# A change to a kernel

A Trainium2 kernel in raw Bass. Each change is traced through the code before it is run; then its result is given, and at the end why.

## The inputs

From the reference program:

~~~python
kernel_name = 'mk_decoder_postln_d1_seqx_r2_d1cd95'
~~~

The reference program's inputs, by name, type and shape:

~~~text
x: float32 [4, 1024, 512]
ctx_1024: float32 [4, 1024, 512]
L0_attn_wq: float32 [512, 1024]
L0_attn_wk: float32 [512, 1024]
L0_attn_wv: float32 [512, 1024]
L0_attn_wo: float32 [1024, 512]
L0_attn_rel_emb: float32 [32, 16]
L0_xattn_Wq: float32 [512, 512]
L0_xattn_bq: float32 [512]
L0_xattn_Wk: float32 [512, 512]
L0_xattn_bk: float32 [512]
L0_xattn_Wv: float32 [512, 512]
L0_xattn_bv: float32 [512]
L0_xattn_Er: float32 [1024, 32]
L0_ffn_Wg: float32 [512, 16]
L0_ffn_bg: float32 [16]
L0_ffn_w1: float32 [16, 512, 512]
L0_ffn_b1: float32 [16, 1]
L0_ffn_w2: float32 [16, 512, 512]
L0_ffn_b2: float32 [16, 1]
L0_ffn_w3: float32 [16, 512, 512]
L0_ffn_b3: float32 [16, 1]
~~~

## The kernel

This version passes the check below. Parts that the changes do not touch are left out, as marked.

~~~python
from contextlib import ExitStack
import numpy as np
import concourse.bass as bass
from concourse import mybir
F32 = mybir.dt.float32
F32R = mybir.dt.float32r
U32 = mybir.dt.uint32
ALU = mybir.AluOpType
ACT = mybir.ActivationFunctionType
AX = mybir.AxisListType
P = 128
S, D = 1024, 512
DC = D // P
ST = S // P
HALF = 512
HEADS = 16
DKV = 64
PAIRS = HEADS // 2
INNER = HEADS * DKV
IC = INNER // P
BUCKETS = 32
LINE = 2 * S
TOEP = 2 * S - P
DH = 32
QUADS = HEADS * DH // P
HPQ = P // DH
TP = 2 * ST
QG = 2 * P
PARTS = 12
WEIGHED = (0, 16, 24, 32)
TABLE_PARTS = {3: [(S + 3 * P, TOEP)], 6: [(S, S + 3 * P)], 7: [(S - P, S), (0, S - P)]}
GROUPS = P // DH
KB = S // DH
XT = HPQ * ST
XV = QUADS * ST
CHUNKS = [(t, n) for t in range(ST) for n in range(0, P * (t + 1), HALF)]
# ... lines 37 to 39 left out
UNITS = [(qd, t, hs) for qd in range(QUADS) for t in range(ST)
         for hs in ([(0, 1, 2, 3)] if t < ST // 2 else [(0, 1), (2, 3)])]
NU = len(UNITS)
FIRST = [sum(len(u[2]) for u in UNITS[:i]) for i in range(NU + 1)]
TURNS = [-(-len(hs) * (t + 1) // 4) for _, t, hs in UNITS]
TURN0 = [sum(TURNS[:i]) for i in range(NU + 1)]
LAST = [max(i for i, u in enumerate(UNITS) if u[:2] == (v // ST, v % ST)) for v in range(XV)]
XSCALE = float(DH) ** -0.5
E, TOPK = 16, 128
EPS = 1e-5
BIG = 3.0e38
EXTRA = 2
WXN = 3 * DC * P + EXTRA
def decoder_layer(nc, x, xT, cT, wqkv, wo, rel, onehot, wx, bv, erT, wg, bg, w1, b1, w2, b2, w3, b3,
                  row_base, ident_in, out):
    B = out.shape[0]
    ROWS = B * E
    with ExitStack() as ctx:
# ... lines 58 to 61 left out
        skew_d = dram("skew_d", [XV, HPQ * P * S])
        x2_d = dram("x2_d", [B * S, D])
        y_d = dram("y_d", [B * S, D])
        logit_d = dram("logit_d", [B, E, S])
        def sem(name):
            return ctx.enter_context(nc.semaphore(name))
# ... lines 68 to 74 stand in the diff
        const_loaded = sem("const_loaded")
        line_made = sem("line_made")
        line_copied = sem("line_copied")
# ... lines 78 to 80 left out
        logits_stored = sem("logits_stored")
# ... lines 82 to 88 left out
        table_loaded = [sem("table_a_loaded"), sem("table_b_loaded")]
        table_rest_loaded = [sem("table_a_rest_loaded"), sem("table_b_rest_loaded")]
        xt_free = sem("xt_free")
        w_free = sem("w_free")
        wqk_free = sem("wqk_free")
        ct_free = sem("ct_free")
        table_free = [sem("table_a_free"), sem("table_b_free")]
# ... lines 96 to 107 left out
        scores_ready = sem("scores_ready")
# ... lines 109 to 117 left out
        slot_read = sem("slot_read")
        q_ready = sem("q_ready")
        k_ready = sem("k_ready")
        probs_scaled = sem("probs_scaled")
        y_added = sem("y_added")
        probs_ready = sem("probs_ready")
# ... lines 124 to 127 left out
        logits_copied = sem("logits_copied")
        max_ready = sem("max_ready")
        sums_inverted = sem("sums_inverted")
# ... lines 131 to 138 left out
        ot_scaled = sem("ot_scaled")
# ... lines 140 to 144 left out
        logits_out = sem("logits_out")
        dve_self = sem("dve_self")
        def sbp(name, shape, dt=F32):
# ... lines 148 to 154 stand in the diff
        base_sb = sbp("base_sb", [B * E, 1])
        stats = sbp("stats", [P, ST, 6])
        mv = sbp("mv", [P, ST, 2])
        veps = sbp("veps", [P, ST])
        root = sbp("root", [P, ST])
        inv = sbp("inv", [P, ST])
        rstd = sbp("rstd", [P, ST])
# ... lines 162 to 164 left out
        xt = sb("xt", [P, DC, S])
        xr = sb("xr", [P, ST, D])
        wct = sb("wct", [P, DC * S])
# ... lines 168 to 171 left out
        table = [sb("table_a", [P, TOEP]), sb("table_b", [P, TOEP])]
        xall = sb("xall", [P, 3 * QUADS, S])
        xk, xq = xall[:, 0:QUADS, :], xall[:, QUADS:2 * QUADS, :]
        xv = xall[:, 2 * QUADS:3 * QUADS, :].rearrange("p q (t n) -> p q t n", t=ST)
        sc_all = sb("sc", [P, 4, S])
        sc = [sc_all[:, i, :] for i in range(4)]
        nmax = sb("nmax", [P, 4])
        pts = sb("pts", [P, 4, ST, QG])
        psums = sb("psums", [P, 4])
        pinv = sb("pinv", [P, 4])
        big = sb("big", [P, IC, S])
        qf = [xall[:, 9, :], xall[:, 11, :]]
        kf = [xall[:, 0, :], big[:, 7, :]]
        vt = xall[:, 10, :].rearrange("p (t n) -> p t n", t=ST)
        ptf = [pts[:, :, :, :].rearrange("p a c n -> p (a c n)"), xall[:, 1:9, :].rearrange("p a n -> p (a n)")]
        relb = [pts[:, 0:2, :, :].rearrange("p a c n -> p (a c n)").rearrange("p (h n) -> p h n", h=HPQ),
                wct[:, :].rearrange("p (h n) -> p h n", h=HPQ), big[:, 4:8, :]]
        ct = pts[:, 2:4, :, :].rearrange("p a c n -> p (a c n)").rearrange("p (c n) -> p c n", c=DC)
        wx_sb = [w_all[:, :], table[0][:, 0:WXN], table[1][:, 0:WXN],
# ... lines 191 to 193 left out
        skw = [big[:, 2 * i:2 * i + 2, :].rearrange("p a n -> p (a n)") for i in range(4)]
        scx = [sc_all[:, 2 * i:2 * i + 2, :].rearrange("p a n -> p (a n)") for i in range(2)]
        xmax = sb("xmax", [P, HPQ * XV])
        xsum = sb("xsum", [P, HPQ * XV])
        xinv = sb("xinv", [P, HPQ * XV])
        x2t = wct[:, :].rearrange("p (c n) -> p c n", c=DC)
        ot_sb = wct[:, 0:2 * P].rearrange("p (i n) -> p i n", i=2)
        o_part = wct[:, 2 * P:6 * P].rearrange("p (i n) -> p i n", i=4)
# ... lines 202 to 208 stand in the diff
        line_sb = big[0:HEADS, 2:4, :].rearrange("p a n -> p (a n)").rearrange("p (c n) -> p c n", c=4)
        block = attn.enter_context(nc.Block())
        def width(t):
            return P * (t + 1)
        def span(u, i):
            w = S if len(UNITS[u][2]) == 2 else HALF
            return slice(w * i, w * i + width(UNITS[u][1]))
# ... lines 216 to 219 left out
        def probs_t(h, t, first, last):
            return ptf[h].rearrange("p (b t i) -> p b t i", b=KB, t=ST)[:, first:last, t, :]
        SCORES = psum[:, 0:4, :].rearrange("p a n -> p (a n)")
# ... lines 223 to 234 stand in the diff
            def load_xt(i):
                sp.dma_start(xt[:, :, :], xT[bass.ds(i, 1), :, :].rearrange("a p n -> (a p) n")
                             .rearrange("p (c n) -> p c n", c=DC)).then_inc(xt_loaded, 16)
            def load_wqk(hp):
                sp.dma_start(w_all[:, 0:2 * DC * P], wqkv[hp, :, 0:2 * DC * P]).then_inc(wqk_loaded, 16)
            def load_wv(hp):
                sp.dma_start(w_all[:, 2 * DC * P:3 * DC * P], wqkv[hp, :, 2 * DC * P:3 * DC * P]
                             ).then_inc(wv_loaded, 16)
            def spread_v():
                sp.wait_ge(v_copied, 1)
                sp.sem_inc(v_copied, -1)
                for c in range(GROUPS):
                    for a in range(GROUPS):
                        sp.dma_start(v_all[DH * a:DH * a + DH, ST * c:ST * c + ST, :], vt[DH * c:DH * c + DH, :, :]
                                     ).then_inc(v_spread, 16)
            def load_table(hp, i, tiles=tuple(TABLE_PARTS)):
                base = rows_d[2 * hp + i].rearrange("p n -> (p n)")
                skewed = base[P - 1:P - 1 + P * (LINE - 1)].rearrange("(p n) -> p n", n=LINE - 1)
                for t in tiles:
                    for lo, hi in TABLE_PARTS[t]:
                        loaded = table_loaded[i] if lo else table_rest_loaded[i]
                        sp.dma_start(table[i][:, lo:hi], skewed[:, lo:hi]).then_inc(loaded, 16)
# ... lines 257 to 260 left out
            load_wv(0)
            sp.wait_ge(rows_stored[0], 16 * 2)
            for i in range(2):
# ... lines 264 to 270 stand in the diff
                def next_wqk(hp):
                    sp.wait_ge(wqk_free, 1)
                    sp.sem_inc(wqk_free, -1)
                    load_wqk(hp)
                def next_table(hp, t):
                    for i in range(2):
                        sp.wait_ge(table_free[i], 1)
                        sp.sem_inc(table_free[i], -1)
                        load_table(hp, i, (t,))
                for hp in range(PAIRS - 1):
                    next_wqk(hp + 1)
                    if hp == 0:
                        sp.wait_ge(rows_stored[1], 16 * (HEADS - 2))
                    next_table(hp + 1, 3)
                    spread_v()
                    load_wv(hp + 1)
                    next_table(hp + 1, 6)
                    next_table(hp + 1, 7)
                spread_v()
                sp.dma_start(wo_sb, wo.rearrange("(c p) n -> p c n", p=P)).then_inc(wo_loaded, 16)
                def load_wx(qd, free=None, uses=1):
                    if free is not None:
# ... lines 293 to 296 left out
                load_wx(1, table_free[0], len(TABLE_PARTS))
                load_wx(2, table_free[1], len(TABLE_PARTS))
                sp.wait_ge(ct_free, 1)
                sp.dma_start(ct, cT[bass.ds(b, 1), :, :].rearrange("a p n -> (a p) n")
                             .rearrange("p (c n) -> p c n", c=DC)).then_inc(ct_loaded, 16)
                load_wx(3, ct_free)
                def load_skewed(u):
                    qd, t, heads = UNITS[u]
                    v, w, nh = qd * ST + t, width(t), len(heads)
                    if u >= 4:
                        sp.wait_ge(max_ready, FIRST[u - 3])
# ... lines 308 to 312 left out
                for v in range(XV):
# ... lines 314 to 317 left out
                    sp.dma_start(skew_d[v, 0:HPQ * P * w].rearrange("(h p n) -> p h n", h=HPQ, p=P),
# ... lines 319 to 322 left out
                for i in (1, 2):
                    sp.wait_ge(rel_stored[i], 16 * len(range(i, XV, 3)))
                def load_swapped(qd):
                    for a, rows in enumerate((xq, xk)):
                        for lo, hi in ((0, DKV), (DKV, 0)):
                            sp.dma_start(swapped[lo:lo + DKV, qd % 3, a, :], rows[hi:hi + DKV, qd, HALF:S]
                                         ).then_inc(swap_loaded[qd % 3], 16)
                load_swapped(0)
                for u in range(2, NU):
# ... lines 332 to 334 left out
                    if u == NU // 2:
# ... lines 336 to 345 left out
                    if u in (12, 14):
                        sp.wait_ge(table_free[u // 14], 1)
                        sp.sem_inc(table_free[u // 14], -1)
# ... lines 349 to 351 left out
                for i in range(3):
                    sp.sem_inc(rel_stored[i], -16 * len(range(i, XV, 3)))
                def store_rows(dst):
                    sp.dma_start(dst[bass.ds(b * S, S), :].rearrange("(t p) d -> p t d", p=P), xr[:, :, :]
                                 ).then_inc(x2_stored, 16)
# ... lines 357 to 371 stand in the diff
                for dst, src in CONSTS:
                    pool.dma_start(dst, src).then_inc(const_loaded, 16)
            with pool.Fori(0, B) as b:
                with pool.Fori(0, PAIRS):
                    for k in range(TP):
                        pool.wait_ge(sums_inverted, k + 1)
                        pool.tensor_scalar(sc[k % 4][:, :], sc[k % 4][:, :], pinv[:, k % 4:k % 4 + 1], 1.0,
                                           ALU.mult, ALU.mult).then_inc(probs_scaled, 1)
                    pool.sem_inc(sums_inverted, -TP)
                def mask_future(u):
                    _, t, heads = UNITS[u]
                    pool.wait_ge(skew_loaded[u % 4], 16 * (u // 4 + 1))
                    near = skw[u % 4].rearrange("p (h n) -> p h n", h=len(heads))[:, :, P * t:P * t + P]
                    pool.affine_select(out=near, in_=near, compare_op=ALU.is_ge, fill=-BIG, base=0,
                                       pattern=[[0, len(heads)], [-1, P]], channel_multiplier=1
                                       ).then_inc(masked, 1)
                def add_output(v):
                    pool.wait_ge(ot_scaled, v + 1)
                    cols = xr[:, v % ST, P * (v // ST):P * (v // ST) + P]
                    pool.tensor_tensor(cols, o_part[:, v % 4, :], cols, ALU.add).then_inc(x_added, 1)
                for u in range(NU + 6):
                    if u < NU:
                        mask_future(u)
                    for v in range(XV):
                        if LAST[v] + 5 == u:
                            add_output(v)
                for i in range(4):
                    pool.sem_inc(skew_loaded[i], -16 * (NU // 4))
        @block.scalar
        def _(act):
            def exp_tile(k, tile, least, total, release=None):
                act.wait_ge(max_ready, k + 1)
                if release is not None:
                    act.sem_inc(release, 1)
                act.activation(tile, tile, ACT.Exp, bias=least, scale=-1.0, accum_out=total
                               ).then_inc(probs_ready, 1)
            def root_of_variance():
# ... lines 409 to 419 stand in the diff
            def copy_q():
                act.wait_ge(q_projected, 1)
                act.sem_inc(q_projected, -1)
                act.copy(qf[0], SLOT[0]).then_inc(q_ready, 1)
            act.wait_ge(line_copied, 1)
            act.dma_start(lines_d, line_sb.rearrange("h c n -> h (c n)")).then_inc(line_stored, 16)
# ... lines 426 to 432 stand in the diff
                    act.sem_inc(o_ready, -1)
                    act.sem_inc(part_weighed, 1)
                    act.copy(big[:, hp, :].rearrange("p (t a i) -> p a t i", t=ST, a=GROUPS),
                             OSUM.rearrange("p a (t i) -> p a t i", t=ST)).then_inc(o_taken, 1)
# ... lines 437 to 449 stand in the diff
                        copy_part(m, vt[:, 2 * m:2 * m + 2, :].rearrange("p m d -> p (m d)"))
                    def copy_qk(i):
# ... lines 452 to 460 stand in the diff
                    exponentials(3)
                    copy_v(1)
                    copy_v(2)
                    exponentials(4)
                    copy_v(3)
                    copy_qk(0)
                    exponentials(5)
                    copy_qk(1)
                    copy_qk(2)
                    exponentials(6)
                    copy_qk(3)
                    copy_qk(4)
                    exponentials(7)
                    for i in range(5, 8):
                        copy_qk(i)
                    act.sem_inc(max_ready, -TP)
                    act.sem_inc(part_projected, -(PARTS if more else 4))
                for hp in range(PAIRS):
                    soften(hp)
                store_o(PAIRS - 1)
                def copy_block(r):
                    a, qd = BLOCKS[r]
                    act.wait_ge(block_for_act, sum(ON_ACT[:r + 1]))
                    act.activation((xq, xk)[a][:, qd, :], SLOT[r % 2], ACT.Identity,
                                   bias=wx_sb[qd][:, WXN - 2 + a:WXN - 1 + a]).then_inc(block_by_act, 1)
                def copy_rel(qd, j):
                    t, n = CHUNKS[j]
                    v, m = qd * ST + t, min(HALF, width(t) - n)
# ... lines 489 to 491 left out
                    act.copy(relb[v % 3][:, 0:2, n:n + m], psum[:, 4:6, 0:m]).then_inc(rel_by_act, 1)
                root_of_variance()
                copy_block(0)
                even_transposes(xt)
                copy_block(2)
                for qd in range(QUADS):
                    for j in range(NCH):
                        copy_rel(qd, j)
                        r = block_end(NCH * qd + j)
                        if r is not None and ON_ACT[r]:
# ... lines 502 to 504 left out
                def copy_xturned(u, g):
                    _, t, heads = UNITS[u]
                    m, v = TURN0[u] + g, UNITS[u][0] * ST + t
# ... lines 508 to 514 left out
                def xexp(u, i):
                    k = FIRST[u] + i
                    exp_tile(k, scx[u % 2][:, span(u, i)], xmax[:, k:k + 1], xsum[:, k:k + 1])
                act.wait_ge(rel_stored[0], 16 * len(range(0, XV, 3)))
                for u in range(NU + 4):
                    for v in range(XV):
                        if LAST[v] + 3 == u:
                            copy_ot(v)
                    for part in range(2):
                        if 1 <= u < NU + 1:
                            half = -(-TURNS[u - 1] // 2)
                            for g in (range(half), range(half, TURNS[u - 1]))[part]:
                                if (TURN0[u - 1] + g) % 2 == 0:
                                    copy_xturned(u - 1, g)
                        if u < NU:
                            nh = len(UNITS[u][2]) // 2
                            for i in range(nh * part, nh * part + nh):
                                xexp(u, i)
                act.sem_inc(max_ready, -FIRST[NU])
                act.sem_inc(pt_for_act, -((TURN0[NU] + 1) // 2))
# ... lines 535 to 541 stand in the diff
                ins.then_inc(dve_self, 1)
                dve.wait_ge(dve_self, 1)
                dve.sem_inc(dve_self, -1)
            def normalize_rows():
                for t in range(ST):
                    ins = dve.bn_aggr(mv[:, t, :], stats[:, t, :])
                done(ins)
                dve.tensor_scalar(veps[:, :], mv[:, :, 1], EPS, None, ALU.add).then_inc(var_ready, 1)
                dve.wait_ge(root_ready, 1)
                dve.sem_inc(root_ready, -1)
                done(dve.reciprocal(inv[:, :], root[:, :]))
                done(dve.tensor_tensor(inv[:, :], inv[:, :], veps[:, :], ALU.mult))
                done(dve.tensor_tensor(root[:, :], root[:, :], inv[:, :], ALU.add))
                done(dve.tensor_scalar(root[:, :], root[:, :], 0.5, None, ALU.mult))
                done(dve.reciprocal(rstd[:, :], root[:, :]))
# ... lines 557 to 564 stand in the diff
                dve.sem_inc(pt_for_dve, -(ST // 2))
            def copy_k():
# ... lines 567 to 595 stand in the diff
                    dve.wait_ge(probs_scaled, k + 1)
                    if t < 2:
                        dve.wait_ge(part_weighed, WEIGHED.index(last))
# ... lines 599 to 615 stand in the diff
                    turn(1, 1, 0, WEIGHED[2])
# ... lines 617 to 622 stand in the diff
                        for h in range(2):
                            dve.wait_ge(probs_turned, 2 * (t - 2) + h + 1)
                            add_bias(t, h)
                        invert_sum(t, 0)
                        if t > 2:
                            turn(t - 1, 1)
                        invert_sum(t, 1)
                    turn(ST - 1, 0)
                    dve.wait_ge(probs_turned, TP - 1)
                    turn(ST - 1, 1)
                    dve.sem_inc(part_weighed, -3)
# ... lines 634 to 640 stand in the diff
                for t in range(ST):
                    dve.wait_ge(y_ready, t + 1)
                    done(dve.tensor_tensor(xr[:, t, :], SLOT[t % 2][:, 0:D], xr[:, t, :], ALU.add))
                    dve.sem_inc(y_added, 1)
                    ins = dve.bn_stats(stats[:, t, :], xr[:, t, :])
                done(ins)
                dve.sem_inc(y_ready, -ST)
                normalize_rows()
                odd_transposes(xt)
                dve.wait_ge(const_loaded, NCONST)
                def copy_block(r):
                    a, qd = BLOCKS[r]
                    dve.wait_ge(block_for_dve, r + 1 - sum(ON_ACT[:r + 1]))
                    if a == 1:
                        dve.tensor_scalar(xk[:, qd, :], SLOT[r % 2], wx_sb[qd][:, WXN - 1:WXN], None, ALU.add
                                          ).then_inc(block_by_dve, 1)
                    else:
                        bias = bv_sb[:, P * qd:P * qd + P].rearrange("p (a n) -> p a n", a=1).to_broadcast([P, ST, P])
                        dve.tensor_tensor(xv[:, qd, :, :], SLOT[r % 2].rearrange("p (t n) -> p t n", t=ST), bias,
                                          ALU.add).then_inc(block_by_dve, 1)
                def copy_rel(qd, j):
                    t, n = CHUNKS[j]
                    v, m = qd * ST + t, min(HALF, width(t) - n)
# ... lines 664 to 666 left out
                    dve.tensor_copy(relb[v % 3][:, 2:4, n:n + m], psum[:, 6:8, 0:m]).then_inc(rel_by_dve, 1)
                copy_block(1)
                for qd in range(QUADS):
                    for j in range(NCH):
                        copy_rel(qd, j)
                        r = block_end(NCH * qd + j)
                        if r is not None and not ON_ACT[r]:
# ... lines 674 to 676 left out
                def add_relative(u, i):
                    k = FIRST[u] + i
                    at = span(u, i)
                    dve.wait_ge(scores_ready, k + 1)
                    dve.wait_ge(masked, u + 1)
                    dve.tensor_tensor_reduce(scx[u % 2][:, at], SCORES[:, at], skw[u % 4][:, at], -XSCALE, BIG,
                                             ALU.add, ALU.min, xmax[:, k:k + 1]).then_inc(max_ready, 1)
                def copy_xturned(u, g):
                    _, t, heads = UNITS[u]
                    m, v = TURN0[u] + g, UNITS[u][0] * ST + t
# ... lines 687 to 690 left out
                def invert_xsums(v):
                    dve.wait_ge(probs_ready, FIRST[LAST[v] + 1])
                    dve.reciprocal(xinv[:, HPQ * v:HPQ * v + HPQ], xsum[:, HPQ * v:HPQ * v + HPQ]
                                   ).then_inc(xsums_inverted, 1)
                def scale_output(v):
# ... lines 696 to 699 left out
                    scale = xinv[:, HPQ * v:HPQ * v + HPQ].rearrange("p (h a) -> p h a", a=1).to_broadcast([P, HPQ, DH])
                    dve.tensor_tensor(o_part[:, v % 4, :].rearrange("p (h d) -> p h d", h=HPQ),
                                      OTURNED.rearrange("p (h d) -> p h d", h=HPQ), scale, ALU.mult
                                      ).then_inc(ot_scaled, 1)
                dve.wait_ge(rel_stored[0], 16 * len(range(0, XV, 3)))
                def row_stats(t):
                    dve.wait_ge(x_added, XV - ST + t + 1)
                    dve.bn_stats(stats[:, t, :], xr[:, t, :])
                for u in range(NU + 7):
# ... lines 709 to 719 stand in the diff
                                if (TURN0[u - 1] + g) % 2 == 1:
                                    copy_xturned(u - 1, g)
                        if part == 0:
                            for v in range(XV):
# ... lines 724 to 727 left out
                done(dve.drain())
                dve.sem_inc(x_added, -XV)
                dve.sem_inc(scores_ready, -FIRST[NU])
                dve.sem_inc(masked, -NU)
                dve.sem_inc(pt_for_dve, -(TURN0[NU] // 2))
                dve.sem_inc(ot_turned, -XV)
                dve.sem_inc(xsums_inverted, -XV)
                normalize_rows()
# ... lines 736 to 748 stand in the diff
        def _(pe):
            def transpose_rows(between=None):
                for t in range(ST):
                    pe.wait_ge(norm_ready, t + 1)
                    if t >= 2:
                        pe.wait_ge(pt_by_dve if t % 2 else pt_by_act, t // 2)
                    for c in range(DC):
                        mm = pe.transpose(PT[t % 2][:, P * c:P * c + P], xr[:, t, P * c:P * c + P], ident[:, :])
                    mm.then_inc(pt_for_dve if t % 2 else pt_for_act, 1)
                    if between is not None:
                        between(t)
                pe.wait_ge(pt_by_act, ST // 2)
                pe.wait_ge(pt_by_dve, ST // 2)
                pe.sem_inc(pt_by_act, -(ST // 2))
                pe.sem_inc(pt_by_dve, -(ST // 2))
                pe.sem_inc(norm_ready, -ST)
            pe.wait_ge(first_loaded, 16 * len(FIRST_CONSTS))
            for c in range(4):
                mm = pe.matmul(psum[0:HEADS, 4 + c, :], rel_sb, onehot_sb[:, c, :], start=True, stop=True)
            mm.then_inc(line_made, 1)
            def project_next():
                pe.wait_ge(xt_loaded, 16)
                pe.sem_inc(xt_loaded, -16)
                project_qk(0)
                project_qk(1)
            def project_qk(a):
                if a == 0:
                    pe.wait_ge(wqk_loaded, 16)
                    pe.sem_inc(wqk_loaded, -16)
                for n in range(2):
                    for c in range(DC):
# ... lines 780 to 786 stand in the diff
                        pe.wait_ge(wv_loaded, 16)
                        pe.sem_inc(wv_loaded, -16)
                    for c in range(DC):
# ... lines 790 to 793 left out
                def project_next_part(i):
# ... lines 795 to 797 left out
                        pe.sem_inc(wqk_loaded, -16)
                    pe.wait_ge(part_taken, i + 1)
                    for c in range(DC):
# ... lines 801 to 815 stand in the diff
                        pe.sem_inc(v_spread, -16 * GROUPS * GROUPS)
                        pe.wait_ge(probs_turned, TP)
                        pe.sem_inc(probs_turned, -TP)
                    for b in range(WEIGHED[part], WEIGHED[part + 1]):
                        for h in range(2):
                            for a in range(GROUPS):
                                rows = slice(DH * a, DH * a + DH)
                                mm = pe.matmul(OSUM[HEAD[h], a, :], v_all[rows, ST * (b % GROUPS) + b // GROUPS, HEAD[h]],
                                               ptf[h][rows, QG * b:QG * b + QG], start=(b == 0), stop=(b == KB - 1))
                    mm.then_inc((part_weighed, part_weighed, o_ready)[part], 1)
                def attend(which, first=False, more=True):
                    def fill(vs, parts=()):
                        for m in vs:
                            project_v(m)
                        if more:
# ... lines 831 to 837 stand in the diff
                            pe.sem_inc(wqk_free, 1)
                    fill((0, 1, 2))
                    score(3, which)
                    fill((3, 4, 5))
                    score(4, which)
                    fill((6, 7), (0,))
                    score(5, which)
# ... lines 845 to 847 left out
                    score(6, which)
                    fill((), (3, 4))
                    score(7, which)
                    fill((), (5, 6, 7))
                    pe.wait_ge(slot_read, TP)
                    pe.sem_inc(slot_read, -TP)
                    if more:
                        pe.wait_ge(part_taken, 9)
                        score(0, 1 - which)
                    pe.wait_ge(part_taken, PARTS if more else 4)
                    pe.sem_inc(part_taken, -(PARTS if more else 4))
                    weigh(0)
                    if more:
# ... lines 861 to 873 stand in the diff
                    attend(0)
                    attend(1)
                attend(0)
# ... lines 877 to 882 left out
                for t in range(ST):
                    if t >= 2:
                        pe.wait_ge(y_added, t - 1)
                    for c in range(IC):
                        mm = pe.matmul(SLOT[t % 2][:, 0:D], big[:, c, P * t:P * t + P], wo_sb[:, c, :],
# ... lines 888 to 892 left out
                def project_part(r, part):
                    a, qd = BLOCKS[r]
                    if part == 0:
# ... lines 896 to 900 left out
                    if a < 2:
                        n = part // 2
                        for c in range(2 * (part % 2), 2 * (part % 2) + 2):
                            mm = pe.matmul(psum[:, 2 * (r % 2) + n, :], wxw[qd][:, a, c, :],
                                           (xt, ct)[a][:, c, HALF * n:HALF * n + HALF], start=(c == 0),
                                           stop=(c == DC - 1))
                    else:
                        for t in range(2 * part, 2 * part + 2):
                            mm = project_xv(r, t)
                    if part == 3:
# ... lines 911 to 960 left out
                def xscore(u):
# ... lines 962 to 965 left out
                    if u >= 1:
                        pe.wait_ge(max_ready, FIRST[u])
                    for n in range(0, w, HALF):
                        m = min(HALF, w - n)
                        for i, h in enumerate(heads):
                            at = span(u, i).start + n
                            if n == 0:
                                rows = slice(DH * h, DH * h + DH)
                                q, k = xq[rows, qd, P * t:P * t + P], xk[rows, qd, 0:m]
                            else:
                                rows = slice(DH * (h ^ 2), DH * (h ^ 2) + DH)
# ... lines 977 to 979 left out
                            if n + m == w:
                                mm.then_inc(scores_ready, 1)
                def xturn(u, g):
# ... lines 983 to 986 left out
                    for i in range(4 * g, min(4 * g + 4, len(heads) * (t + 1))):
                        if i % (t + 1) == 0 or i == 4 * g:
                            pe.wait_ge(probs_ready, FIRST[u] + i // (t + 1) + 1)
# ... lines 990 to 993 left out
                def xweigh(v):
                    qd, t = v // ST, v % ST
                    if v >= 1:
                        pe.wait_ge(ot_scaled, v)
                    pe.wait_ge(pt_by_act, (TURN0[LAST[v] + 1] + 1) // 2)
                    pe.wait_ge(pt_by_dve, TURN0[LAST[v] + 1] // 2)
                    for c in range(t + 1):
                        for h in range(HPQ):
                            at = P * (h * (t + 1) + c)
                            mm = pe.matmul(OT[DH * h:DH * h + DH, :], xv[:, qd, c, DH * h:DH * h + DH],
# ... lines 1004 to 1008 left out
                for u in range(NU + 4):
                    if u < NU:
                        xscore(u)
                    for part in range(2):
                        if 1 <= u < NU + 1:
                            half = -(-TURNS[u - 1] // 2)
                            for g in (range(half), range(half, TURNS[u - 1]))[part]:
                                xturn(u - 1, g)
                        for v in range(XV):
                            if part == 0 and LAST[v] + 3 == u:
                                turn_back(v)
                            if part == 1 and LAST[v] + 2 == u:
                                xweigh(v)
                pe.sem_inc(pt_by_act, -((TURN0[NU] + 1) // 2))
                pe.sem_inc(pt_by_dve, -(TURN0[NU] // 2))
# ... lines 1024 to 1042 stand in the diff
            return ffn.enter_context(nc.sbuf_tensor(name, shape, dt))
        pr = sf("pr", [ROWS, S])
        left = [sf("left0", [ROWS, S]), sf("left1", [ROWS, S])]
# ... lines 1046 to 1051 left out
        vals = sf("vals", [P, B, E])
        rows = sf("rows", [P, B, E + 1], U32)
# ... lines 1054 to 1066 left out
        BANK = [psum[:, i, :] for i in range(8)]
# ... lines 1068 to 1101 left out
        def _(sp):
            sp.dma_start(pr[:, :], logit_d.rearrange("b e n -> (b e) n")).then_inc(lg_loaded, 16)
# ... lines 1104 to 1123 left out
        def _(pool):
# ... lines 1125 to 1136 left out
            with pool.Fori(0, E) as e:
# ... lines 1138 to 1145 left out
                for b in range(B):
                    pool.indirect_dma_start(y_d, bass.IndirectOffsetOnAxis(ap=idx_s[:, b:b + 1], axis=0),
                                            oute[:, b, :], None, compute_op=ALU.add).then_inc(scattered[b], 16)
# ... lines 1149 to 1151 left out
            for b in range(B):
                pool.wait_ge(gathered[b], 16 * (E + 1))
# ... lines 1154 to 1171 left out
        def _(dve):
            def done(ins):
                ins.then_inc(dve_self, 1)
                dve.wait_ge(dve_self, 1)
                dve.sem_inc(dve_self, -1)
# ... lines 1177 to 1191 left out
            dve.tensor_scalar(row_no[:, :], top_at[:, :], base_sb[:, 0:1], None, ALU.add).then_inc(picked, 1)
# ... lines 1193 to 1203 left out
            with dve.Fori(0, E) as e:
                for layer in range(2):
                    for c in range(DC):
                        dve.wait_ge(hid_full, DC * layer + c + 1)
                        src = BANK[4 * (1 - layer) + c][:, 0:NT]
                        dve.tensor_scalar(hid[layer][:, c, :], src, (bias1, bias2)[layer][:, bass.ds(e, 1)], 0.0,
                                          ALU.add, ALU.max).then_inc(hid_ready, 1)
# ... lines 1211 to 1213 left out
                for b in range(B):
# ... lines 1215 to 1217 left out
                    dve.tensor_scalar(oute[:, b, :], BANK[4 + b], bias3[:, bass.ds(e, 1)],
                                      vals[:, b, bass.ds(e, 1)], ALU.add, ALU.mult).then_inc(y_taken, 1)
                dve.sem_inc(y_full, -B)
                done(dve.drain())
                dve.sem_inc(oute_ready, 1)
            for b in range(B):
                f, i = fin[b % 2], b % 2
                dve.wait_ge(fin_loaded[i], 16 * (b // 2 + 1))
                for t in range(ST):
                    ins = dve.bn_stats(fstats[:, i, t, :], f[:, t, :])
                done(ins)
                for t in range(ST):
                    ins = dve.bn_aggr(fmv[:, i, t, :], fstats[:, i, t, :])
                done(ins)
                dve.tensor_scalar(fve[:, i, :], fmv[:, i, :, 1], EPS, None, ALU.add).then_inc(fin_var, 1)
# ... lines 1233 to 1239 left out
                for t in range(ST):
                    ins = dve.tensor_scalar(f[:, t, :], f[:, t, :], fmv[:, i, t, 0:1], finv[:, i, t:t + 1],
# ... lines 1242 to 1342 left out
~~~

## The check

Each version is built for the chip and then run in the instruction-level simulator with its race detector on. The run must end, and the outputs must be finite and agree with the reference within bounds. A version can fail by a data race, a semaphore race, a deadlock, NaN or inf, wrong values, a read of memory that it has not written, or a refusal by the build. The simulator fills memory that was never written with NaN and refuses most reads of bytes that still belong to an earlier tile. The race detector takes semaphore waits and drains, with what follows from them, as order. Queue order serves between TensorE's matmuls and transposes, except in the row-tile case below; on another engine it does not order a compute instruction's write after an earlier compute instruction's read, whatever the distance. It also counts as data races, when nothing orders them, two engines on one PSUM bank and 32-partition quadrant, reads included; two matmuls from different row tiles of one tiling mode into one bank and quadrant; and two Pool instructions in which different Q7 cores both read or both write the same 16 partitions, the cores being counted from each operand's start partition. A wait on an engine's compute instruction covers its earlier compute instructions. Most reads of SBUF or PSUM bytes last written under another tensor's name are refused, padding included.

## Change 1, to the kernel above

~~~diff
--- before.py
+++ after.py
@@ -68,7 +68,7 @@
         psum = ctx.enter_context(nc.psum_tensor("psum", [P, 8, HALF], F32))
         SLOT = [psum[:, 0:2, :].rearrange("p a n -> p (a n)"), psum[:, 2:4, :].rearrange("p a n -> p (a n)")]
         PT = [psum[:, 4, :], psum[:, 5, :]]
-        OB = [psum[:, 6, :], psum[:, 7, :]]
+        LOGITS = psum[:, 7, 0:2 * P]
         TURN = [psum[:, 4, :], psum[:, 5, :], psum[:, 6, :]]
         OSUM = psum[:, 4:8, 0:2 * P]
         SPARE = [psum[:, 4 + i, 2 * P:4 * P] for i in range(4)]
@@ -148,7 +148,7 @@
             return ctx.enter_context(nc.sbuf_tensor(name, shape, dt))
         ident = sbp("ident", [P, P])
         wg_sb = sbp("wg_sb", [P, DC, E])
-        bg_sb = sbp("bg_sb", [E, 1])
+        bg_sb = sbp("bg_sb", [P, 1])
         bias1 = sbp("bias1", [P, E])
         bias2 = sbp("bias2", [P, E])
         bias3 = sbp("bias3", [P, E])
@@ -202,7 +202,7 @@
         swapped = wct[:, S:4 * S].rearrange("p (i a n) -> p i a n", i=3, a=2)
         er_sb = sb("er_sb", [P, S])
         bv_sb = sb("bv_sb", [P, D])
-        lg = sc[1][0:E, :]
+        lg = big[:, 5, 0:QG]
         HEAD = (slice(0, DKV), slice(DKV, P))
         rel_sb = sc[0][0:BUCKETS, 0:HEADS]
         onehot_sb = big[0:BUCKETS, 0:2, :].rearrange("p a n -> p (a n)").rearrange("p (c n) -> p c n", c=4)
@@ -223,12 +223,12 @@
         OT, OTURNED = psum[:, 7, 0:P], psum[:, 7, P:2 * P]
         FIRST_CONSTS = [(rel_sb, rel), (onehot_sb, onehot.rearrange("b (c n) -> b c n", c=4)), (ident[:, :], ident_in)]
         CONSTS = [(wg_sb[:, :, :], wg.rearrange("(c p) e -> p c e", p=P)),
-                  (bg_sb[:, :], bg.rearrange("(e a) -> e a", a=1)),
                   (bias1[:, :], b1.rearrange("e a -> a e").to_broadcast([P, E])),
                   (bias2[:, :], b2.rearrange("e a -> a e").to_broadcast([P, E])),
                   (bias3[:, :], b3.rearrange("e a -> a e").to_broadcast([P, E])),
                   (base_sb[:, :], row_base), (bv_sb[:, :], bv.rearrange("(a d) -> a d", a=1).to_broadcast([P, D]))] + \
-                 [(er_sb[DH * i:DH * i + DH, :], erT) for i in range(HPQ)]
+                 [(er_sb[DH * i:DH * i + DH, :], erT) for i in range(HPQ)] + \
+                 [(bg_sb[E * i:E * i + E, :], bg.rearrange("(e a) -> e a", a=1)) for i in range(P // E)]
         NCONST = 16 * len(CONSTS)
         @block.sync
         def _(sp):
@@ -264,7 +264,7 @@
                 load_table(0, i)
             for h in range(2, HEADS):
                 sp.dma_start(rows_d[h], lines_d[h:h + 1, :].to_broadcast([P, LINE])).then_inc(rows_stored[1], 16)
-            sp.sem_inc(logits_stored, 16)
+            sp.sem_inc(logits_stored, 16 * GROUPS)
             with sp.Fori(0, B) as b:
                 sp.dma_start(xr[:, :, :], x[bass.ds(b, 1), :, :].rearrange("a (t p) d -> p (a t) d", p=P)
                              ).then_inc(xr_loaded, 16)
@@ -357,15 +357,13 @@
                 store_rows(x2_d)
                 sp.wait_ge(logits_out, 1)
                 sp.sem_inc(logits_out, -1)
-                sp.dma_start(logit_d[bass.ds(b, 1), :, :].rearrange("a e n -> (a e) n"), lg
-                             ).then_inc(logits_stored, 16)
+                for g in range(GROUPS):
+                    sp.dma_start(logit_d[bass.ds(b, 1), :, QG * g:QG * g + QG].rearrange("a e n -> (a e) n"),
+                                 lg[DH * g:DH * g + E, :]).then_inc(logits_stored, 16)
                 store_rows(y_d)
                 sp.wait_ge(x2_stored, 32)
                 sp.sem_inc(x2_stored, -32)
-            sp.wait_ge(logits_stored, 16)
-            for i in range(2):
-                sp.wait_ge(table_loaded[i], 48)
-                sp.wait_ge(table_rest_loaded[i], 16)
+            sp.wait_ge(logits_stored, 16 * GROUPS)
         @block.gpsimd
         def _(pool):
             with nc.allow_non_contiguous_dma(reason="small constants"):
@@ -409,11 +407,13 @@
                 act.wait_ge(var_ready, 1)
                 act.sem_inc(var_ready, -1)
                 act.activation(root[:, :], veps[:, :], ACT.Sqrt).then_inc(root_ready, 1)
-            def even_transposes(rows):
+            def even_transposes(rows, between=None):
                 for t in range(0, ST, 2):
                     act.wait_ge(pt_for_act, t // 2 + 1)
                     act.copy(rows[:, :, P * t:P * t + P], PT[0].rearrange("p (c n) -> p c n", c=DC)
                              ).then_inc(pt_by_act, 1)
+                    if between is not None:
+                        between(t)
                 act.sem_inc(pt_for_act, -(ST // 2))
             act.wait_ge(line_made, 1)
             act.copy(line_sb, psum[0:HEADS, 4:8, :]).then_inc(line_copied, 1)
@@ -426,7 +426,18 @@
             act.wait_ge(line_stored, 16)
             for h in range(2):
                 act.dma_start(rows_d[h], lines_d[h:h + 1, :].to_broadcast([P, LINE])).then_inc(rows_stored[0], 16)
+            def exponential(t, h):
+                k = 2 * t + h
+                exp_tile(k, sc[k % 4][:, :], nmax[:, k % 4:k % 4 + 1], psums[:, k % 4:k % 4 + 1],
+                         release=slot_read)
+                if t in TABLE_PARTS:
+                    act.sem_inc(table_free[h], 1)
+            def exponentials(t):
+                exponential(t, 0)
+                exponential(t, 1)
             copy_q()
+            exponentials(0)
+            exponentials(1)
             with act.Fori(0, B):
                 def store_o(hp):
                     act.wait_ge(o_ready, 1)
@@ -437,13 +448,6 @@
                 def copy_part(i, out):
                     act.wait_ge(part_projected, i + 1)
                     act.copy(out, SPARE[i % 4]).then_inc(part_taken, 1)
-                def exponentials(t):
-                    for h in range(2):
-                        k = 2 * t + h
-                        exp_tile(k, sc[k % 4][:, :], nmax[:, k % 4:k % 4 + 1], psums[:, k % 4:k % 4 + 1],
-                                 release=slot_read)
-                        if t in TABLE_PARTS:
-                            act.sem_inc(table_free[h], 1)
                 def soften(hp):
                     more = hp < PAIRS - 1
                     def copy_v(m):
@@ -452,9 +456,12 @@
                         if more:
                             buf = (kf, qf)[i // 4][1 - hp % 2]
                             copy_part(4 + i, buf[:, QG * (i % 4):QG * (i % 4) + QG])
-                    exponentials(0)
-                    exponentials(1)
                     if hp > 0:
+                        exponentials(0)
+                        exponentials(1)
+                        if hp - 1 == 5:
+                            act.wait_ge(logits_stored, 16 * GROUPS)
+                            act.sem_inc(logits_stored, -16 * GROUPS)
                         store_o(hp - 1)
                     exponentials(2)
                     copy_v(0)
@@ -535,7 +542,7 @@
                 act.sem_inc(ot_ready, -XV)
                 root_of_variance()
                 copy_q()
-                even_transposes(x2t)
+                even_transposes(x2t, lambda t: exponential(t // 4, t // 2 % 2))
         @block.vector
         def _(dve):
             def done(ins):
@@ -557,8 +564,10 @@
                 for t in range(ST):
                     dve.tensor_scalar(xr[:, t, :], xr[:, t, :], mv[:, t, 0:1], rstd[:, t:t + 1],
                                       ALU.subtract, ALU.mult).then_inc(norm_ready, 1)
-            def odd_transposes(rows):
+            def odd_transposes(rows, between=None):
                 for t in range(1, ST, 2):
+                    if between is not None:
+                        between(t)
                     dve.wait_ge(pt_for_dve, t // 2 + 1)
                     dve.tensor_copy(rows[:, :, P * t:P * t + P], PT[1].rearrange("p (c n) -> p c n", c=DC)
                                     ).then_inc(pt_by_dve, 1)
@@ -567,29 +576,34 @@
                 dve.wait_ge(k_projected, 1)
                 dve.sem_inc(k_projected, -1)
                 dve.tensor_copy(kf[0], SLOT[1]).then_inc(k_ready, 1)
+            def add_bias(t, h):
+                k = 2 * t + h
+                if t == 0:
+                    dve.wait_ge(table_loaded[h], 48)
+                    dve.sem_inc(table_loaded[h], -48)
+                if t == 1:
+                    dve.wait_ge(table_rest_loaded[h], 16)
+                    dve.sem_inc(table_rest_loaded[h], -16)
+                dve.wait_ge(scores_ready, k + 1)
+                off = P * (ST - 1 - t)
+                dve.tensor_tensor_reduce(sc[k % 4][:, :], SLOT[h], table[h][:, off:off + S], -1.0,
+                                         BIG, ALU.add, ALU.min, nmax[:, k % 4:k % 4 + 1]
+                                         ).then_inc(max_ready, 1)
+            def invert_sum(t, h):
+                k = 2 * t + h
+                dve.wait_ge(probs_ready, k + 1)
+                dve.reciprocal(pinv[:, k % 4:k % 4 + 1], psums[:, k % 4:k % 4 + 1]
+                               ).then_inc(sums_inverted, 1)
+            def open_pair(t):
+                add_bias(t, 0)
+                add_bias(t, 1)
+                invert_sum(t, 0)
+                invert_sum(t, 1)
             dve.sem_inc(part_weighed, 3)
             copy_k()
+            open_pair(0)
+            open_pair(1)
             with dve.Fori(0, B):
-                dve.wait_ge(logits_stored, 16)
-                dve.sem_inc(logits_stored, -16)
-                def add_bias(t, h):
-                    k = 2 * t + h
-                    if t == 0:
-                        dve.wait_ge(table_loaded[h], 48)
-                        dve.sem_inc(table_loaded[h], -48)
-                    if t == 1:
-                        dve.wait_ge(table_rest_loaded[h], 16)
-                        dve.sem_inc(table_rest_loaded[h], -16)
-                    dve.wait_ge(scores_ready, k + 1)
-                    off = P * (ST - 1 - t)
-                    dve.tensor_tensor_reduce(sc[k % 4][:, :], SLOT[h], table[h][:, off:off + S], -1.0,
-                                             BIG, ALU.add, ALU.min, nmax[:, k % 4:k % 4 + 1]
-                                             ).then_inc(max_ready, 1)
-                def invert_sum(t, h):
-                    k = 2 * t + h
-                    dve.wait_ge(probs_ready, k + 1)
-                    dve.reciprocal(pinv[:, k % 4:k % 4 + 1], psums[:, k % 4:k % 4 + 1]
-                                   ).then_inc(sums_inverted, 1)
                 def turn(t, h, first=0, last=KB):
                     k = 2 * t + h
                     tile = sc[k % 4][:, :].rearrange("p (b i) -> p b i", b=KB)
@@ -599,17 +613,11 @@
                     ins = dve.transpose(probs_t(h, t, first, last), tile[:, first:last, :])
                     if last == KB:
                         ins.then_inc(probs_turned, 1)
-                def add_biases():
-                    add_bias(0, 0)
-                    add_bias(0, 1)
-                    invert_sum(0, 0)
-                    invert_sum(0, 1)
+                def cross_border():
+                    open_pair(0)
                     turn(0, 0, 0, WEIGHED[1])
                     turn(0, 1, 0, WEIGHED[1])
-                    add_bias(1, 0)
-                    add_bias(1, 1)
-                    invert_sum(1, 0)
-                    invert_sum(1, 1)
+                    open_pair(1)
                     turn(0, 0, WEIGHED[1], WEIGHED[2])
                     turn(0, 1, WEIGHED[1], WEIGHED[2])
                     turn(1, 0, 0, WEIGHED[2])
@@ -617,6 +625,7 @@
                     for t in range(2):
                         for h in range(2):
                             turn(t, h, WEIGHED[2], KB)
+                def add_biases():
                     for t in range(2, ST):
                         if t > 2:
                             turn(t - 1, 0)
@@ -634,7 +643,12 @@
                     dve.sem_inc(scores_ready, -TP)
                     dve.sem_inc(probs_ready, -TP)
                     dve.sem_inc(probs_scaled, -TP)
-                with dve.Fori(0, PAIRS):
+                for t in range(2):
+                    for h in range(2):
+                        turn(t, h)
+                add_biases()
+                with dve.Fori(0, PAIRS - 1):
+                    cross_border()
                     add_biases()
                 dve.wait_ge(xr_loaded, 16)
                 dve.sem_inc(xr_loaded, -16)
@@ -709,11 +723,10 @@
                     for t in range(ST):
                         if LAST[XV - ST + t] + 7 == u:
                             row_stats(t)
+                    if u < NU:
+                        for i in range(len(UNITS[u][2])):
+                            add_relative(u, i)
                     for part in range(2):
-                        if u < NU:
-                            nh = len(UNITS[u][2]) // 2
-                            for i in range(nh * part, nh * part + nh):
-                                add_relative(u, i)
                         if 1 <= u < NU + 1:
                             half = -(-TURNS[u - 1] // 2)
                             for g in (range(half), range(half, TURNS[u - 1]))[part]:
@@ -736,13 +749,13 @@
                 done(dve.drain())
                 dve.sem_inc(x2_ready, 1)
                 copy_k()
-                odd_transposes(x2t)
+                odd_transposes(x2t, lambda t: add_bias(t // 4, t // 2 % 2))
+                for t in range(2):
+                    for h in range(2):
+                        invert_sum(t, h)
                 dve.wait_ge(logits_ready, 1)
                 dve.sem_inc(logits_ready, -1)
-                for n in range(2):
-                    ins = dve.tensor_scalar(lg[:, HALF * n:HALF * n + HALF], OB[n][0:E, :], bg_sb[:, 0:1], None,
-                                            ALU.add)
-                done(ins)
+                done(dve.tensor_scalar(lg, LOGITS, bg_sb[:, 0:1], None, ALU.add))
                 dve.sem_inc(logits_copied, 1)
                 dve.sem_inc(logits_out, 1)
         @block.tensor
@@ -780,7 +793,26 @@
                         mm = pe.matmul(psum[:, 2 * a + n, :], w_sb[:, a, c, :],
                                        xt[:, c, HALF * n:HALF * n + HALF], start=(c == 0), stop=(c == DC - 1))
                 mm.then_inc((q_projected, k_projected)[a], 1)
-            project_next()
+            def score(t, which):
+                if t >= 1:
+                    pe.wait_ge(slot_read, 2 * t)
+                for n in range(2):
+                    for h in range(2):
+                        mm = pe.matmul(psum[:, 2 * h + n, :], qf[which][HEAD[h], P * t:P * t + P],
+                                       kf[which][HEAD[h], HALF * n:HALF * n + HALF], start=True, stop=True)
+                        if n == 1:
+                            mm.then_inc(scores_ready, 1)
+            def open_self():
+                project_next()
+                pe.wait_ge(q_ready, 1)
+                pe.sem_inc(q_ready, -1)
+                pe.wait_ge(k_ready, 1)
+                pe.sem_inc(k_ready, -1)
+                pe.sem_inc(wqk_free, 1)
+                score(0, 0)
+            open_self()
+            score(1, 0)
+            pe.sem_inc(logits_copied, 1)
             with pe.Fori(0, B):
                 def project_v(m):
                     if m == 0:
@@ -801,15 +833,6 @@
                         mm = pe.matmul(SPARE[m], w_sb[:, a, c, :], xt[:, c, QG * m:QG * m + QG],
                                        start=(c == 0), stop=(c == DC - 1))
                     mm.then_inc(part_projected, 1)
-                def score(t, which):
-                    if t >= 1:
-                        pe.wait_ge(slot_read, 2 * t)
-                    for n in range(2):
-                        for h in range(2):
-                            mm = pe.matmul(psum[:, 2 * h + n, :], qf[which][HEAD[h], P * t:P * t + P],
-                                           kf[which][HEAD[h], HALF * n:HALF * n + HALF], start=True, stop=True)
-                            if n == 1:
-                                mm.then_inc(scores_ready, 1)
                 def weigh(part):
                     if part == 0:
                         pe.wait_ge(v_spread, 16 * GROUPS * GROUPS)
@@ -831,7 +854,10 @@
                             for i in parts:
                                 project_next_part(i)
                     score(2, which)
-                    if not first:
+                    if first:
+                        pe.wait_ge(logits_copied, 1)
+                        pe.sem_inc(logits_copied, -1)
+                    else:
                         pe.wait_ge(o_taken, 1)
                         pe.sem_inc(o_taken, -1)
                         if more:
@@ -861,13 +887,6 @@
                         score(1, 1 - which)
                     weigh(1)
                     weigh(2)
-                pe.wait_ge(q_ready, 1)
-                pe.sem_inc(q_ready, -1)
-                pe.wait_ge(k_ready, 1)
-                pe.sem_inc(k_ready, -1)
-                pe.sem_inc(wqk_free, 1)
-                score(0, 0)
-                score(1, 0)
                 attend(0, first=True)
                 attend(1)
                 with pe.Fori(0, PAIRS // 2 - 2):
@@ -1024,19 +1043,18 @@
                 pe.sem_inc(ot_copied, -XV)
                 for i in range(3):
                     pe.sem_inc(swap_loaded[i], -64 * len(range(i, QUADS, 3)))
-                project_next()
-                transpose_rows()
+                pe.wait_ge(ot_scaled, XV)
+                pe.sem_inc(ot_scaled, -XV)
                 pe.sem_inc(probs_ready, -FIRST[NU])
-                pe.sem_inc(ot_scaled, -XV)
                 pe.sem_inc(rel_by_act, -NCH * QUADS)
                 pe.sem_inc(rel_by_dve, -NCH * QUADS)
-                for n in range(2):
-                    for c in range(DC):
-                        mm = pe.matmul(OB[n][0:E, :], wg_sb[:, c, :], x2t[:, c, HALF * n:HALF * n + HALF],
+                open_self()
+                transpose_rows(lambda t: score(1, 0) if t == 3 else None)
+                for c in range(DC):
+                    for g in range(GROUPS):
+                        mm = pe.matmul(LOGITS[DH * g:DH * g + E, :], wg_sb[:, c, :], x2t[:, c, QG * g:QG * g + QG],
                                        start=(c == 0), stop=(c == DC - 1))
                 mm.then_inc(logits_ready, 1)
-                pe.wait_ge(logits_copied, 1)
-                pe.sem_inc(logits_copied, -1)
         attn.close()
         ffn = ExitStack()
         def sf(name, shape, dt=F32):
~~~

### Trace

**Step 1. Inventory, in the diff's order.**
- `OB` (banks 6 and 7) gives way to `LOGITS = psum[:, 7, 0:2 * P]`.
- `bg_sb` grows from [E, 1] to [P, 1].
- `lg` moves from `sc[1][0:E, :]` to `big[:, 5, 0:QG]`.
- `CONSTS` drops one `bg` load and gains eight of 16 partitions.
- SP starts `logits_stored` at 64, stores logits in four DMAs, and drops the closing table waits.
- ACT: `even_transposes` takes `between`; `exponential(t, h)` is hoisted; `exponentials(0)` and `(1)` run before the loop and at each batch's end; the `logits_stored` wait sits before `store_o(5)`.
- DVE: `odd_transposes` takes `between`; `add_bias` and `invert_sum` are hoisted; `open_pair` and `cross_border` are new; the pair loop runs PAIRS - 1 trips after a peeled first; `add_relative` is no longer split by `part`; the logits copy is one instruction.
- PE: `score` is hoisted; `open_self` is new; `attend(first)` waits on `logits_copied`; the tail of a batch is reordered, including `ot_scaled`; logits matmuls use four column tiles.

**Step 2. Constants.** `NCONST = 16 * len(CONSTS)` follows the list. The eight loads write `bg_sb[E * i:E * i + E]` for i = 0..7, so all 128 partitions are written before `dve.wait_ge(const_loaded, NCONST)` passes. Closed.

**Step 3. The logits matmuls.** Outputs are `LOGITS[DH * g:DH * g + E, :]`, 16 partitions at 0, 32, 64 and 96, 256 columns, one bank. With c outer and g inner, four groups are open in bank 7 at once. Do their `start=True` flags clear each other? The Trainium skill's PSUM page gives the zero region as bank by written quadrants, and each g has its own quadrant, so no. The contraction is 128 rows throughout, so row tiles do not differ.

DVE then reads all of `LOGITS`, including partitions 16 to 31 of each quadrant, which these matmuls leave alone. `OSUM[HEAD[h], a, :]` with a = 3 wrote bank 7, columns 0 to 255, all 128 partitions, under the same tensor name, so they are not unwritten. SP stores only the 16 useful rows of each quadrant.

**Step 4. `lg` in `big[:, 5]`.** Earlier users are `skw[2]` and `relb[2]`, finished in the x phase; DVE passes `done(dve.drain())` before the copy. The next writer is `store_o(5)`, run when hp = 6, after `act.wait_ge(logits_stored, 16 * GROUPS)`. Values: 64 at the start, 0 after batch 0's wait, 64 again after four DMAs; SP's last wait takes the final 64. Ordered and balanced.

**Step 5. Start-up.** PE runs `open_self()`, then `score(1, 0)`, which waits `slot_read` 2. ACT copies q, then `exponentials(0)` waits `max_ready` 1 and 2, which DVE gives in `open_pair(0)` from `scores_ready` 1 and 2. Each ACT exponential adds one to `slot_read`, so `score(1, 0)` proceeds. `rel_sb` lies in `sc[0]`; DVE overwrites it only after `scores_ready`, which covers PE's earlier matmul. No cycle.

**Step 6. Batch end, transposes with pair 0.** DVE at t = 1 does `add_bias(0, 0)`, t = 3 `(0, 1)`, t = 5 `(1, 0)`, t = 7 `(1, 1)`. ACT after t = 0, 2, 4, 6 does the matching exponentials. PE issues `score(1, 0)` after transposing t = 3 and needs `slot_read` 2, from ACT after its t = 2 copy, which needs `max_ready` 2 from DVE at t = 3 before its odd copy. Besides `norm_ready`, PE's t = 3 transpose itself waits only for `pt_by_dve` 1. It drains.

**Step 7. Shared counters at the batch end.** `scores_ready` is lowered by DVE before `copy_k`, and PE scores only after `k_ready`. `max_ready` is lowered by ACT before `copy_q`, and PE waits `q_ready`. `probs_ready` is lowered by PE with `-FIRST[NU]`; its other waiter in the x phase is DVE's `invert_xsums(v)`. The new `pe.wait_ge(ot_scaled, XV)` comes after the last `scale_output`. `scale_output`'s wait lines are left out, but its operand `xinv` needs that inversion, so this clear appears ordered.

**Step 8. `ot_scaled` itself.** Who else waits on it? Pool does, in `add_output(v)`: `pool.wait_ge(ot_scaled, v + 1)`. At v = 31 this needs 32. The new PE lines are adjacent:

`pe.wait_ge(ot_scaled, XV)` then `pe.sem_inc(ot_scaled, -XV)`.

XV = 4 * 8 = 32. DVE's 32nd `.then_inc(ot_scaled, 1)` releases both PE and Pool. Nothing makes PE's subtraction follow Pool's wait. If PE goes first, the counter reads 0, and Pool, at v = 31 or still at an earlier v, waits for a value that does not return.

Before the change, the subtraction stood after `transpose_rows()`. That waits `norm_ready` up to 8, and DVE gives it after `row_stats` waits `x_added` up to `XV - ST + t + 1` = 32, which Pool's add raises after its own `ot_scaled` wait. That chain closed the order; the move removes it.

Does another line restore it? PE's earlier waits, such as `xweigh`'s `ot_scaled` v, belong before the 32nd increment, and any wait in the unseen `turn_back(31)` also precedes `scale_output(31)`, which reads its result. So no earlier PE wait can imply that Pool has passed v = 31. The lines between the wait and the clear are printed in full: there are none.

**Step 9. Remaining places.** `add_relative` for all heads at the top of u needs only `xscore(u)`, which PE issues whole before `xturn(u - 1)`; writing `scx[u % 2]` follows `scores_ready` of u, issued after `xturn(u - 2)`. Closed. `logits_copied` gets one from PE before the loop, and `attend(first)` takes it. The peeled `turn(t, h)` waits `part_weighed` `WEIGHED.index(KB)` = 3, primed to 3. Removing SP's closing table waits is matched by `add_bias`, which now consumes the last prefetch.

**Step 10. Weighing.** The one fault found is PE clearing `ot_scaled` without order against Pool's last wait. On an unlucky schedule it would hang, but it is unordered on every schedule, so the detector should name it first, in batch 0. Forecast: a semaphore race.

Verdict before the run: it fails with a semaphore race (chance of passing: 5 in 100).

### Result

The version failed with a semaphore race.

~~~text
SemaphoreRace: PE (I-8658) decrements semaphore 178:ot_scaled from 32 to 0 and is not ordered after Pool (I-1055)'s wait for it >= 31, which this update can make false again: on hardware the wait may pass before that, after it, or never.
~~~

## Trying a fix

Step 8 found this fault: PE's decrement of 178:ot_scaled from 32 to 0 is the moved `-XV` line, and Pool's wait for >= 31 is `add_output(30)`. The clear must follow Pool's waits; placing it after `transpose_rows` restores that, while the early wait keeps guarding `probs_ready`.

~~~diff
--- before.py
+++ after.py
@@ -1045,5 +1045,4 @@
                     pe.sem_inc(swap_loaded[i], -64 * len(range(i, QUADS, 3)))
                 pe.wait_ge(ot_scaled, XV)
-                pe.sem_inc(ot_scaled, -XV)
                 pe.sem_inc(probs_ready, -FIRST[NU])
                 pe.sem_inc(rel_by_act, -NCH * QUADS)
@@ -1051,4 +1050,5 @@
                 open_self()
                 transpose_rows(lambda t: score(1, 0) if t == 3 else None)
+                pe.sem_inc(ot_scaled, -XV)
                 for c in range(DC):
                     for g in range(GROUPS):
~~~

PE waits for `norm_ready` 8, which DVE raises only after `x_added` 32, which Pool raises after its last `ot_scaled` wait. The clear still precedes the next batch's increments, so the count stays balanced at 32. The opened next pair and the `probs_ready` clear are not delayed. The remaining risk is a second fault at the batch border or in batch 1, likely in left-out lines; the order chains traced there hold. Chance of passing: 83 in 100.

The patched version passed the check.

The run confirms that with `pe.sem_inc(ot_scaled, -XV)` behind `transpose_rows` the version passes in the simulator; it was not run on a chip. The patch cures the fault. It gives up only the early place of that one clear; the opened pair, the early wait and the early `probs_ready`, `rel_by_act` and `rel_by_dve` clears stay. The forecast expected any second fault likely in left-out lines, which was a guess; none showed.

## Why change 1 failed

The deciding rule, from the race detector's message, is that a decrement must be ordered after every wait it can make false, also one on a third engine.

Before the change the clear stood after `transpose_rows()`, behind the `norm_ready` and `x_added` chain that step 8 gives, so Pool's last wait came first.

A run on the chip can hang: engines run unsynchronised by the Trainium skill's architecture page, so if PE subtracts before Pool has read the value, Pool blocks and `x_added` stalls DVE. That hang is not run.

The trace in hindsight. Step 8 decided it. It worked v = 31, while the message names the wait of v = 30, which the step covered with "or still at an earlier v". Step 9's "needs only `xscore(u)`" is too narrow, since the printed `add_relative` also waits on `masked`; its conclusion stands. Step 4's list of earlier users of `big[:, 5]` is short: `store_o(5)` also writes it, and the output projection reads it, both before the x phase; its conclusion stands too.

Step 7 rested on left-out lines of `scale_output`, and step 8 on an unseen `turn_back`. The patched version keeps the `probs_ready` clear before `open_self()` as well as the four-quadrant logits, so its pass bears out steps 3 and 7 for the simulator, along with the start-up and batch-end handshakes of steps 5 and 6.

To carry over. When a semaphore's reset is moved earlier on one engine, list every other engine that waits on it, and check that a chain from each one's last wait still reaches the reset; a wait for the full count by the resetting engine does not supply that chain where the counted increments do not themselves follow the other engine's last wait.
